# A change to a kernel

A Trainium2 kernel in raw Bass. Each change is traced through the code before it is run; then its result is given, and at the end why.

## The inputs

From the reference program:

~~~python
kernel_name = 'mk_gnn_ffn_d1_gnn_r8_e90bd3'
~~~

The reference program's inputs, by name, type and shape:

~~~text
x: float32 [1250, 512]
src: int32 [20000]
dst: int32 [20000]
L0_gnn_W_self: float32 [512, 512]
L0_gnn_b_self: float32 [512]
L0_gnn_W_neigh: float32 [512, 512]
L0_gnn_b_neigh: float32 [512]
L0_gnn_ln_gamma: float32 [512]
L0_gnn_ln_beta: float32 [512]
L0_ffn_router_w: float32 [64, 512]
L0_ffn_w1: float32 [256, 512]
L0_ffn_b1: float32 [256]
L0_ffn_w2: float32 [512, 256]
L0_ffn_b2: float32 [512]
~~~

## The kernel

This version passes the check below.

~~~python
import numpy as np
import concourse.bass as bass
from concourse import mybir
from contextlib import ExitStack
N_NODES, N_EDGES, DIM, FFN, EXPERTS, CAPACITY = 1250, 20000, 512, 256, 64, 512
LN_EPS = 1e-5
ROWS = 125
TILES = N_NODES // ROWS
PAIRS = TILES // 2
KC = DIM // 128
FC = FFN // 128
GROUP = 25
GROUPS = N_NODES // GROUP
PER_TILE = ROWS // GROUP
FIFTHS = 5
FIFTH = N_NODES // FIFTHS
ALIGN = 16
WINDOW = 512
WCHUNKS = WINDOW // 128
STARTS = N_EDGES // ALIGN - WINDOW // ALIGN + 1
SAMPLES = N_EDGES // ALIGN // ROWS
ECHUNKS = -(-N_EDGES // 128)
EFULL = N_EDGES // 128
SH, SW, SG, SF = 64.0, 256.0, 64.0, 16.0
def gnn_ffn(nc, x, windows, src, dst, w_neigh_t, w_self_t, b_neigh, b_self, gamma, beta,
            router_t, w1_t, b1, w2_t, b2, out):
    f32, f16, i32, u32 = mybir.dt.float32, mybir.dt.float16, mybir.dt.int32, mybir.dt.uint32
    ALU, ACT, AX = mybir.AluOpType, mybir.ActivationFunctionType, mybir.AxisListType
    with ExitStack() as ctx:
        def sb(name, shape, dt=f32):
            return ctx.enter_context(nc.sbuf_tensor(name, shape, dt))
        def bank(name):
            return ctx.enter_context(nc.psum_tensor(name, [128, 512], f32))
        def sem(name):
            return ctx.enter_context(nc.semaphore(name))
        x_all = sb("x_all", [ROWS, TILES, DIM])
        h_all = sb("h_all", [ROWS, TILES, DIM])
        s_all = sb("s_all", [ROWS, TILES, DIM])
        g_hi = sb("g_hi", [ROWS, TILES, DIM], f16)
        g_lo = sb("g_lo", [ROWS, TILES, DIM], f16)
        adj_flat = sb("adj", [ROWS, TILES * N_NODES], f16)
        adj = adj_flat[:, :].rearrange("p (t n) -> p t n", t=TILES)
        wn_raw = sb("wn_raw", [128, KC, DIM])
        ws_raw = sb("ws_raw", [128, KC, DIM])
        w1_raw = sb("w1_raw", [128, KC, FFN])
        wr_raw = sb("wr_raw", [128, KC, EXPERTS])
        w2_raw = sb("w2_raw", [128, FC, DIM])
        wn_hi, wn_lo = sb("wn_hi", [128, KC, DIM], f16), sb("wn_lo", [128, KC, DIM], f16)
        ws_hi, ws_lo = sb("ws_hi", [128, KC, DIM], f16), sb("ws_lo", [128, KC, DIM], f16)
        w1_hi, w1_lo = sb("w1_hi", [128, KC, FFN], f16), sb("w1_lo", [128, KC, FFN], f16)
        wr_hi, wr_lo = sb("wr_hi", [128, KC, EXPERTS], f16), sb("wr_lo", [128, KC, EXPERTS], f16)
        w2_hi, w2_lo = sb("w2_hi", [128, FC, DIM], f16), sb("w2_lo", [128, FC, DIM], f16)
        bneigh = sb("bneigh", [ROWS, DIM])
        bself = sb("bself", [ROWS, DIM])
        gam = sb("gam", [ROWS, DIM])
        bet = sb("bet", [ROWS, DIM])
        b2_bc = sb("b2_bc", [ROWS, DIM])
        b1_col = sb("b1_col", [128, FC])
        ident = sb("ident", [128, 128])
        iota = sb("iota", [128, N_NODES + 1], f16)
        earlier = sb("earlier", [ROWS, ROWS], f16)
        ones = sb("ones", [ROWS, ROWS], f16)
        onesf = sb("onesf", [128, 1])
        minus_half = sb("minus_half", [ROWS, 2])
        dst_all = sb("dst_all", [ROWS, N_EDGES // ROWS], i32)
        samples = sb("samples", [ROWS, SAMPLES])
        bounds = sb("bounds", [ROWS, GROUPS])
        below_sum = sb("below_sum", [ROWS, GROUPS])
        start_f = sb("start_f", [GROUPS, 1])
        start_u = sb("start_u", [GROUPS, 1], u32)
        base_col = sb("base_col", [GROUPS, 1])
        n_valid = sb("n_valid", [GROUPS, 1])
        missed = sb("missed", [1, 1], i32)
        key_col = sb("key_col", [128, 2, WCHUNKS, GROUPS])
        hot_row_flat = sb("hot_row", [128, PER_TILE * WCHUNKS * ROWS], f16)
        hot_col_flat = sb("hot_col", [128, PER_TILE * WCHUNKS * FIFTH], f16)
        hot_row = hot_row_flat[:, :].rearrange("p (q c r) -> p q c r", q=PER_TILE, c=WCHUNKS)
        hot_col = hot_col_flat[:, :].rearrange("p (q c r) -> p q c r", q=PER_TILE, c=WCHUNKS)
        count_stage = sb("count_stage", [ROWS, PER_TILE, FIFTH], f16)
        stats = sb("stats", [ROWS, 2, 6])
        mv = sb("mv", [ROWS, 2, 2])
        rstd = sb("rstd", [ROWS, 2, 1])
        ve = sb("ve", [ROWS, 2, 1])
        hT_hi, hT_lo = sb("hT_hi", [128, 2, KC, ROWS], f16), sb("hT_lo", [128, 2, KC, ROWS], f16)
        g_f = sb("g_f", [ROWS, 2, DIM])
        stats1, mv1 = sb("stats1", [ROWS, 2, 6]), sb("mv1", [ROWS, 2, 2])
        stats2, mv2 = sb("stats2", [ROWS, 2, 6]), sb("mv2", [ROWS, 2, 2])
        ve1, rstd1 = sb("ve1", [ROWS, 2, 1]), sb("rstd1", [ROWS, 2, 1])
        ve2, rstd2 = sb("ve2", [ROWS, 2, 1]), sb("rstd2", [ROWS, 2, 1])
        deg = sb("deg", [ROWS, 2, 1])
        inv_deg = sb("inv_deg", [ROWS, 2, 1])
        relu_in = wn_raw[0:ROWS, 0:2, :]
        x1 = wn_raw[0:ROWS, 2:4, :]
        n1 = ws_raw[0:ROWS, 0:2, :]
        n1g = ws_raw[0:ROWS, 2:4, :]
        xn = g_f[:, :, :]
        xT_hi, xT_lo = sb("xT_hi", [128, KC, 2, ROWS], f16), sb("xT_lo", [128, KC, 2, ROWS], f16)
        scratch = adj_flat[0:GROUPS, :]
        def edge_words(first, rows, dt):
            part = scratch[:, 2 * WINDOW * first:2 * WINDOW * (first + rows)].bitcast(dt)
            return part.rearrange("p (a b) -> p a b", a=rows) if rows > 1 else part
        win_i = edge_words(0, 2, i32).rearrange("p a b -> p (a b)")
        win = edge_words(2, 2, f32)
        keys = edge_words(4, 2, f32)
        below = adj_flat[:, 18 * WINDOW:18 * WINDOW + 2 * GROUPS * SAMPLES].bitcast(f32).rearrange(
            "p (g s) -> p g s", g=GROUPS)
        local, valid, fifth = edge_words(6, 1, f32), edge_words(7, 1, f32), edge_words(8, 1, f32)
        hot_words = hot_row_flat[:, :]
        hid = hot_words[:, 0:4 * FC * ROWS].bitcast(f32).rearrange("p (f n) -> p f n", f=FC)
        hid_hi = hot_words[:, 4 * FC * ROWS:6 * FC * ROWS].rearrange("p (f n) -> p f n", f=FC)
        hid_lo = hot_words[:, 6 * FC * ROWS:8 * FC * ROWS].rearrange("p (f n) -> p f n", f=FC)
        logits = sb("logits", [ROWS, 2, EXPERTS])
        top = sb("top", [ROWS, 2])
        shifted = sb("shifted", [ROWS, 2, EXPERTS])
        expd = sb("expd", [ROWS, 2, EXPERTS])
        esum = sb("esum", [ROWS, 2])
        rsum = sb("rsum", [ROWS, 2])
        probs = sb("probs", [ROWS, 2, EXPERTS])
        best = sb("best", [ROWS, 2, 8])
        best_at = sb("best_at", [ROWS, 2, 8], u32)
        best_f = sb("best_f", [ROWS, 2, 8])
        first_hot = sb("first_hot", [ROWS, 2, EXPERTS], f16)
        chosen = sb("chosen", [ROWS, 2, EXPERTS], f16)
        chosen_sum = sb("chosen_sum", [ROWS, EXPERTS], f16)
        chosen_p = sb("chosen_p", [ROWS, 2, EXPERTS])
        kept_p = sb("kept_p", [ROWS, 2, EXPERTS])
        gate = sb("gate", [ROWS, 2, 1])
        gate_s = sb("gate_s", [ROWS, 2, 1])
        hot_words = hot_col_flat[0:ROWS, :]
        b2g = hot_words[:, 0:4 * DIM].bitcast(f32).rearrange("p (u n) -> p u n", u=2)
        x2b = hot_words[:, 4 * DIM:8 * DIM].bitcast(f32).rearrange("p (u n) -> p u n", u=2)
        p_T, p_G, p_S, p_A0, p_A1, p_R, p_D, p_P = [bank(n) for n in
            ("p_T", "p_G", "p_S", "p_A0", "p_A1", "p_R", "p_D", "p_P")]
        p_A = [p_A0, p_A1]
        p_N = [p_G, p_S]
        p_H, p_Y = p_A0, p_A1
        dst_in, win_in, bias_in, w1_in, wr_in, w2_in, wn_in, ws_in = [sem(n) for n in
            ("dst_in", "win_in", "bias_in", "w1_in", "wr_in", "w2_in", "wn_in", "ws_in")]
        x_in = [sem(f"x_in{t}") for t in range(TILES)]
        const_step, const_done = sem("const_step"), sem("const_done")
        below_done, start_counted, start_done = sem("below_done"), sem("start_counted"), sem("start_done")
        keys_done, keys_turned, key_cols_done = sem("keys_done"), sem("keys_turned"), sem("key_cols_done")
        missed_counted, missed_done = sem("missed_counted"), sem("missed_done")
        w_hi_done, w_lo_done = sem("w_hi_done"), sem("w_lo_done")
        dve_step, pool_step = sem("dve_step"), sem("pool_step")
        var_done, rstd_done, h_done, xb_done = sem("var_done"), sem("rstd_done"), sem("h_done"), sem("xb_done")
        hT_made, hT_hi_done, hT_lo_done = sem("hT_made"), sem("hT_hi_done"), sem("hT_lo_done")
        g_made, g_f_done, g_hi_done, g_lo_done = sem("g_made"), sem("g_f_done"), sem("g_hi_done"), sem("g_lo_done")
        s_made, s_raw_done, s_done = sem("s_made"), sem("s_raw_done"), sem("s_done")
        hot_done, counts_made, counts_staged = sem("hot_done"), sem("counts_made"), sem("counts_staged")
        counts_moved = [sem(f"counts_moved{q}") for q in range(PER_TILE)]
        neigh_made, deg_read, neigh_read = sem("neigh_made"), sem("deg_read"), sem("neigh_read")
        var1_done, rstd1_done, n1_done, x2_done = sem("var1_done"), sem("rstd1_done"), sem("n1_done"), sem("x2_done")
        var2_done, rstd2_done, xn_done = sem("var2_done"), sem("rstd2_done"), sem("xn_done")
        xT_made, xT_hi_done, xT_lo_done = sem("xT_made"), sem("xT_hi_done"), sem("xT_lo_done")
        logits_made, logits_read, shifted_done, exp_done = (sem("logits_made"), sem("logits_read"),
                                                           sem("shifted_done"), sem("exp_done"))
        chosen_done, sum_done, pos_made, gate_done = sem("chosen_done"), sem("sum_done"), sem("pos_made"), sem("gate_done")
        hid_made, gelu_done, hid_done = sem("hid_made"), sem("gelu_done"), sem("hid_done")
        y_made, x2b_done, out_done, stored = sem("y_made"), sem("x2b_done"), sem("out_done"), sem("stored")
        block = ctx.enter_context(nc.Block())
        @block.sync
        def _(sp):
            sp.dma_start(dst_all[:, :], dst.rearrange("(p k) -> p k", p=ROWS)).then_inc(dst_in, 16)
            def load_x(t):
                sp.dma_start(x_all[:, t, :], x[t * ROWS:(t + 1) * ROWS, :]).then_inc(x_in[t], 16)
            load_x(0)
            sp.dma_start(wn_raw[:, :, :], w_neigh_t.rearrange("(k p) n -> p k n", p=128)).then_inc(wn_in, 16)
            load_x(1)
            sp.dma_start(ws_raw[:, :, :], w_self_t.rearrange("(k p) n -> p k n", p=128)).then_inc(ws_in, 16)
            load_x(2)
            for row, to in ((b_neigh, bneigh), (b_self, bself), (beta, bet), (gamma, gam), (b2, b2_bc)):
                sp.dma_start(to[:, :], row.partition_broadcast(ROWS)).then_inc(bias_in, 16)
            for t in range(3, 5):
                load_x(t)
            sp.dma_start(w1_raw[:, :, :], w1_t.rearrange("(k p) n -> p k n", p=128)).then_inc(w1_in, 16)
            sp.dma_start(wr_raw[:, :, :], router_t.rearrange("(k p) n -> p k n", p=128)).then_inc(wr_in, 16)
            sp.dma_start(w2_raw[:, :, :], w2_t.rearrange("(k p) n -> p k n", p=128)).then_inc(w2_in, 16)
            sp.dma_start(b1_col[:, :], b1[:, :]).then_inc(w1_in, 16)
            for t in range(5, TILES):
                load_x(t)
            for t in range(TILES):
                for q in range(PER_TILE):
                    sp.wait_ge(counts_staged, PER_TILE * t + q + 1)
                    for f in range(FIFTHS):
                        sp.dma_start(adj[GROUP * q:GROUP * (q + 1), t, FIFTH * f:FIFTH * (f + 1)],
                                     count_stage[GROUP * f:GROUP * (f + 1), q, :]).then_inc(counts_moved[q], 16)
            for i in range(TILES):
                sp.wait_ge(out_done, i + 1)
                sp.dma_start(out[i * ROWS:(i + 1) * ROWS, :], s_all[:, i, :]).then_inc(stored, 16)
            sp.wait_ge(stored, 16 * TILES)
        @block.gpsimd
        def _(pool):
            steps = [0]
            def chain(ins):
                steps[0] += 1
                ins.then_inc(pool_step, 1)
                pool.wait_ge(pool_step, steps[0])
            pool.iota(bounds[:, :], [[GROUP, GROUPS]], base=0, channel_multiplier=0,
                      allow_small_or_imprecise_dtypes=True).then_inc(const_done, 1)
            pool.memset(minus_half[:, :], -0.5).then_inc(const_done, 1)
            pool.memset(onesf[:, :], 1.0).then_inc(const_done, 1)
            chain(pool.memset(ident[:, :], 0.0))
            pool.affine_select(out=ident[:, :], in_=ident[:, :], compare_op=ALU.not_equal, fill=1.0, base=0,
                               pattern=[[-1, 128]], channel_multiplier=1).then_inc(const_done, 1)
            pool.iota(base_col[:, :], [[0, 1]], base=0, channel_multiplier=GROUP,
                      allow_small_or_imprecise_dtypes=True).then_inc(const_done, 1)
            pool.wait_ge(const_done, 5)
            def inv_std(var_sem, rstd_sem, mean_var, v_e, r, t):
                pool.wait_ge(var_sem, t + 1)
                chain(pool.tensor_scalar(v_e[:, t % 2, :], mean_var[:, t % 2, 1:2], LN_EPS, None, ALU.add))
                pool.tensor_tensor(r[:, t % 2, :], v_e[:, t % 2, :], minus_half[:, 0:1], ALU.pow).then_inc(rstd_sem, 1)
            inv_std(var_done, rstd_done, mv, ve, rstd, 0)
            pool.iota(iota[:, :], [[1, N_NODES + 1]], base=0, channel_multiplier=0,
                      allow_small_or_imprecise_dtypes=True).then_inc(const_done, 1)
            pool.wait_ge(start_done, 1)
            pool.indirect_dma_start(win_i, None, windows[:, :],
                                    bass.IndirectOffsetOnAxis(start_u[:, 0:1], 0)).then_inc(win_in, 16)
            inv_std(var_done, rstd_done, mv, ve, rstd, 1)
            chain(pool.memset(ones[:, :], 1.0))
            pool.affine_select(out=earlier[:, :], in_=ones[:, :], compare_op=ALU.is_gt, fill=0.0, base=0,
                               pattern=[[1, ROWS]], channel_multiplier=-1).then_inc(const_done, 1)
            pool.memset(chosen_sum[:, :], 0.0).then_inc(const_done, 1)
            pool.wait_ge(bias_in, 80)
            for t in range(TILES):
                if t + 2 < TILES:
                    inv_std(var_done, rstd_done, mv, ve, rstd, t + 2)
                pool.wait_ge(h_done, t + 1)
                pool.tensor_tensor(x_all[:, t, :], x_all[:, t, :], bet[:, :], ALU.add).then_inc(xb_done, 1)
                pool.wait_ge(g_hi_done, t + 1)
                pool.tensor_tensor(g_lo[:, t, :], g_f[:, t % 2, :], g_hi[:, t, :], ALU.subtract).then_inc(g_lo_done, 1)
                pool.wait_ge(s_raw_done, t + 1)
                pool.tensor_tensor(s_all[:, t, :], s_all[:, t, :], bself[:, :], ALU.add).then_inc(s_done, 1)
            def gnn_out(i):
                pool.wait_ge(n1_done, i + 1)
                chain(pool.tensor_tensor(n1g[:, i % 2, :], n1[:, i % 2, :], gam[:, :], ALU.mult))
                pool.tensor_tensor(x_all[:, i, :], n1g[:, i % 2, :], x_all[:, i, :], ALU.add).then_inc(x2_done, 1)
            def gated_bias(i):
                pool.wait_ge(gate_done, i // 2 + 1)
                if i >= 2:
                    pool.wait_ge(out_done, i - 1)
                chain(pool.tensor_scalar(b2g[:, i % 2, :], b2_bc[:, :], gate[:, i % 2, :], None, ALU.mult))
                pool.tensor_tensor(x2b[:, i % 2, :], b2g[:, i % 2, :], x_all[:, i, :], ALU.add).then_inc(x2b_done, 1)
            for j in range(-1, PAIRS + 1):
                a = 2 * (j + 1)
                if j >= 1:
                    gated_bias(2 * j - 2)
                    gated_bias(2 * j - 1)
                if a < TILES:
                    for i in (a, a + 1):
                        inv_std(var1_done, rstd1_done, mv1, ve1, rstd1, i)
                        gnn_out(i)
                        inv_std(var2_done, rstd2_done, mv2, ve2, rstd2, i)
        @block.scalar
        def _(act):
            def split_hi(raw, hi, into):
                act.activation(hi[:], raw[:], ACT.Copy, scale=SW).then_inc(w_hi_done, 1)
            act.wait_ge(wn_in, 16)
            split_hi(wn_raw, wn_hi, 0)
            def stage_counts(g):
                t, q = divmod(g, PER_TILE)
                act.wait_ge(counts_made, g + 1)
                if t >= 1:
                    act.wait_ge(counts_moved[q], 16 * FIFTHS * t)
                act.activation(count_stage[:, q, :], p_A[g % 2][0:ROWS, 0:FIFTH], ACT.Copy).then_inc(counts_staged, 1)
            for t in range(TILES + 1):
                g0 = PER_TILE * (t - 1)
                if t < TILES:
                    act.wait_ge(hT_made, t + 1)
                    if t >= 2:
                        act.wait_ge(s_made, t - 1)
                    act.activation(hT_hi[:, t % 2, :, :], p_T[:, 0:KC * ROWS], ACT.Copy, scale=SH).then_inc(hT_hi_done, 1)
                if t == 0:
                    act.wait_ge(ws_in, 16)
                    split_hi(ws_raw, ws_hi, 1)
                if t >= 1:
                    stage_counts(g0)
                    stage_counts(g0 + 1)
                if t < TILES:
                    act.wait_ge(g_f_done, t + 1)
                    act.activation(g_hi[:, t, :], g_f[:, t % 2, :], ACT.Copy).then_inc(g_hi_done, 1)
                if t >= 1:
                    stage_counts(g0 + 2)
                    stage_counts(g0 + 3)
                if t < TILES:
                    act.wait_ge(s_made, t + 1)
                    act.activation(s_all[:, t, :], p_S[0:ROWS, :], ACT.Copy, scale=1.0 / (SH * SW)).then_inc(s_raw_done, 1)
                if t >= 1:
                    stage_counts(g0 + 4)
                if t == 2:
                    act.wait_ge(w1_in, 32)
                    split_hi(w1_raw, w1_hi, 2)
                if t == 3:
                    act.wait_ge(wr_in, 16)
                    split_hi(wr_raw, wr_hi, 3)
                if t == 4:
                    act.wait_ge(w2_in, 16)
                    split_hi(w2_raw, w2_hi, 4)
            for j in range(PAIRS):
                for i in (2 * j, 2 * j + 1):
                    act.wait_ge(xT_made, i + 1)
                    if j >= 1:
                        act.wait_ge(hid_made, j)
                    act.activation(xT_hi[:, :, i % 2, :], p_T[:, 0:KC * ROWS].rearrange("p (k n) -> p k n", k=KC),
                                   ACT.Copy, scale=SH).then_inc(xT_hi_done, 1)
                act.wait_ge(shifted_done, j + 1)
                act.activation(expd[:, :, :], shifted[:, :, :], ACT.Exp).then_inc(exp_done, 1)
                act.wait_ge(hid_made, j + 1)
                if j >= 1:
                    act.wait_ge(hid_done, j)
                for k in range(FC):
                    ins = act.activation(hid[:, k, :], p_H[:, 2 * ROWS * k:2 * ROWS * (k + 1)], ACT.Gelu,
                                         bias=b1_col[:, k:k + 1], scale=1.0 / (SH * SW))
                ins.then_inc(gelu_done, 1)
        @block.tensor
        def _(pe):
            def products(bank_ap, pairs_, n_chunks, made):
                for k in range(n_chunks):
                    for m, (a, b) in enumerate(pairs_):
                        ins = pe.matmul(bank_ap, a(k), b(k), start=(k == 0 and m == 0),
                                        stop=(k == n_chunks - 1 and m == len(pairs_) - 1))
                if made is not None:
                    ins.then_inc(made, 1)
            def turn_h(t):
                pe.wait_ge(h_done, t + 1)
                if t >= 1:
                    pe.wait_ge(hT_lo_done, t)
                for k in range(KC):
                    ins = pe.transpose(p_T[:, ROWS * k:ROWS * (k + 1)], h_all[:, t, 128 * k:128 * (k + 1)],
                                       ident[0:ROWS, 0:ROWS])
                ins.then_inc(hT_made, 1)
            def h_times(t, w_hi, w_lo, bank_, made):
                products(bank_[0:ROWS, :], [(lambda k: hT_hi[:, t % 2, k, :], lambda k: w_hi[:, k, :]),
                                            (lambda k: hT_hi[:, t % 2, k, :], lambda k: w_lo[:, k, :]),
                                            (lambda k: hT_lo[:, t % 2, k, :], lambda k: w_hi[:, k, :])], KC, made)
            def count(g):
                q = g % PER_TILE
                pe.wait_ge(hot_done, g + 1)
                if g >= 2:
                    pe.wait_ge(counts_staged, g - 1)
                for c in range(WCHUNKS):
                    ins = pe.matmul(p_A[g % 2][0:ROWS, 0:FIFTH], hot_row[:, q, c, :], hot_col[:, q, c, :],
                                    start=(c == 0), stop=(c == WCHUNKS - 1))
                ins.then_inc(counts_made, 1)
            pe.wait_ge(const_done, 5)
            pe.wait_ge(below_done, 1)
            pe.matmul(p_R[0:GROUPS, 0:1], below_sum[:, :], onesf[0:ROWS, :], start=True, stop=True).then_inc(start_counted, 1)
            for t in range(TILES + 1):
                g0 = PER_TILE * (t - 1)
                if t < TILES:
                    turn_h(t)
                if t >= 1:
                    count(g0)
                    count(g0 + 1)
                if t < TILES:
                    if t == 0:
                        pe.wait_ge(w_lo_done, 1)
                    pe.wait_ge(hT_lo_done, t + 1)
                    if t >= 1:
                        pe.wait_ge(g_f_done, t)
                    h_times(t, wn_hi, wn_lo, p_G, g_made)
                if t >= 1:
                    count(g0 + 2)
                    count(g0 + 3)
                if t < TILES:
                    if t == 0:
                        pe.wait_ge(w_lo_done, 2)
                    if t >= 1:
                        pe.wait_ge(s_raw_done, t)
                    h_times(t, ws_hi, ws_lo, p_S, s_made)
                if t >= 1:
                    count(g0 + 4)
                if t == 0:
                    pe.wait_ge(keys_done, 1)
                    for n in range(2 * WCHUNKS):
                        kind, c = divmod(n, WCHUNKS)
                        ins = pe.transpose(p_R[:, GROUPS * n:GROUPS * (n + 1)], keys[:, kind, 128 * c:128 * (c + 1)],
                                           ident[0:GROUPS, 0:GROUPS])
                    ins.then_inc(keys_turned, 1)
                    pe.matmul(p_D[0:1, 0:1], n_valid[:, :], onesf[0:GROUPS, :], start=True, stop=True).then_inc(missed_counted, 1)
            for q in range(PER_TILE):
                pe.wait_ge(counts_moved[q], 16 * FIFTHS * TILES)
            pe.wait_ge(g_lo_done, TILES)
            pe.wait_ge(w_lo_done, 5)
            pe.wait_ge(const_done, 8)
            pe.wait_ge(missed_done, 1)
            def neighbours(i):
                src_tile = slice(ROWS * i, ROWS * (i + 1))
                if i < 2:
                    pe.wait_ge(s_raw_done, TILES)
                else:
                    pe.wait_ge(neigh_read, i - 1)
                if i >= 1:
                    pe.wait_ge(deg_read, i)
                for b in range(TILES):
                    pe.matmul(p_N[i % 2][0:ROWS, :], adj[:, b, src_tile], g_hi[:, b, :], start=(b == 0), stop=False)
                    pe.matmul(p_N[i % 2][0:ROWS, :], adj[:, b, src_tile], g_lo[:, b, :], start=False, stop=(b == TILES - 1))
                    ins = pe.matmul(p_D[0:ROWS, i % 2:i % 2 + 1], adj[:, b, src_tile], ones[:, 0:1],
                                    start=(b == 0), stop=(b == TILES - 1))
                ins.then_inc(neigh_made, 1)
            def turn_xn(i):
                pe.wait_ge(xn_done, i + 1)
                if i >= 1:
                    pe.wait_ge(xT_lo_done, i)
                for k in range(KC):
                    ins = pe.transpose(p_T[:, ROWS * k:ROWS * (k + 1)], xn[:, i % 2, 128 * k:128 * (k + 1)],
                                       ident[0:ROWS, 0:ROWS])
                ins.then_inc(xT_made, 1)
            def route(j):
                pe.wait_ge(xT_lo_done, 2 * j + 2)
                if j >= 1:
                    pe.wait_ge(logits_read, j)
                for u in range(2):
                    products(p_R[0:ROWS, EXPERTS * u:EXPERTS * (u + 1)],
                             [(lambda k: xT_hi[:, k, u, :], lambda k: wr_hi[:, k, :]),
                              (lambda k: xT_hi[:, k, u, :], lambda k: wr_lo[:, k, :]),
                              (lambda k: xT_lo[:, k, u, :], lambda k: wr_hi[:, k, :])], KC,
                             logits_made if u == 1 else None)
            def hidden(j):
                if j >= 1:
                    pe.wait_ge(gelu_done, j)
                for f in range(FC):
                    cols = slice(128 * f, 128 * (f + 1))
                    products(p_H[:, 2 * ROWS * f:2 * ROWS * (f + 1)],
                             [(lambda k: w1_hi[:, k, cols], lambda k: xT_hi[:, k, :, :]),
                              (lambda k: w1_hi[:, k, cols], lambda k: xT_lo[:, k, :, :]),
                              (lambda k: w1_lo[:, k, cols], lambda k: xT_hi[:, k, :, :])], KC,
                             hid_made if f == FC - 1 else None)
            def positions(j):
                pe.wait_ge(chosen_done, j + 1)
                if j >= 1:
                    pe.wait_ge(sum_done, j)
                    pe.wait_ge(gate_done, j)
                for u in range(2):
                    to = p_P[0:ROWS, EXPERTS * u:EXPERTS * (u + 1)]
                    pe.matmul(to, ones[:, :], chosen_sum[:, :], start=True, stop=False)
                    if u == 1:
                        pe.matmul(to, ones[:, :], chosen[:, 0, :], start=False, stop=False)
                    ins = pe.matmul(to, earlier[:, :], chosen[:, u, :], start=False, stop=True)
                ins.then_inc(pos_made, 1)
            def ffn_out(i):
                u = i % 2
                pe.wait_ge(hid_done, i // 2 + 1)
                if i >= 1:
                    pe.wait_ge(out_done, i)
                tok = slice(ROWS * u, ROWS * (u + 1))
                products(p_Y[0:ROWS, :], [(lambda k: hid_hi[:, k, tok], lambda k: w2_hi[:, k, :]),
                                          (lambda k: hid_hi[:, k, tok], lambda k: w2_lo[:, k, :]),
                                          (lambda k: hid_lo[:, k, tok], lambda k: w2_hi[:, k, :])], FC, y_made)
            for j in range(-1, PAIRS + 1):
                a, b, c = 2 * (j + 1), 2 * j, 2 * (j - 1)
                if a < TILES:
                    neighbours(a)
                if c >= 0:
                    positions(j - 1)
                if 0 <= b < TILES:
                    turn_xn(b)
                if c >= 0:
                    ffn_out(c)
                if a < TILES:
                    neighbours(a + 1)
                if 0 <= b < TILES:
                    turn_xn(b + 1)
                if c >= 0:
                    ffn_out(c + 1)
                if 0 <= b < TILES:
                    route(j)
                    hidden(j)
        @block.vector
        def _(dve):
            steps = [0]
            def chain(ins):
                steps[0] += 1
                ins.then_inc(dve_step, 1)
                dve.wait_ge(dve_step, steps[0])
            def ts(o, i, s1, s2, op0, op1=None):
                return dve.tensor_scalar(o, i, s1, s2, op0) if op1 is None else dve.tensor_scalar(o, i, s1, s2, op0, op1)
            def stt(o, i0, s, i1, op0, op1):
                return dve.scalar_tensor_tensor(out=o, in0=i0, scalar=s, in1=i1, op0=op0, op1=op1)
            def statistics(src_ap, st, m, done):
                chain(dve.bn_stats(st, src_ap))
                dve.bn_aggr(m, st).then_inc(done, 1)
            def stats_x(t):
                dve.wait_ge(x_in[t], 16)
                if t >= 2:
                    dve.wait_ge(rstd_done, t - 1)
                    dve.wait_ge(h_done, t - 1)
                statistics(x_all[:, t, :], stats[:, t % 2, :], mv[:, t % 2, :], var_done)
            def norm_x(t):
                dve.wait_ge(var_done, t + 1)
                dve.wait_ge(rstd_done, t + 1)
                ts(h_all[:, t, :], x_all[:, t, :], mv[:, t % 2, 0:1], rstd[:, t % 2, :],
                   ALU.subtract, ALU.mult).then_inc(h_done, 1)
            def split_lo(raw, hi, lo, n):
                dve.wait_ge(w_hi_done, n + 1)
                stt(lo[:], raw[:], SW, hi[:], ALU.mult, ALU.subtract).then_inc(w_lo_done, 1)
            dve.wait_ge(dst_in, 16)
            dve.wait_ge(const_done, 5)
            chain(dve.tensor_copy(samples[:, :], dst_all[:, ::ALIGN]))
            chain(dve.tensor_tensor(below[:, :, :], samples[:, :].unsqueeze(1).broadcast_to([ROWS, GROUPS, SAMPLES]),
                                    bounds[:, :].unsqueeze(2).broadcast_to([ROWS, GROUPS, SAMPLES]), ALU.is_lt))
            dve.tensor_reduce(below_sum[:, :], below[:, :, :], AX.X, ALU.add).then_inc(below_done, 1)
            stats_x(0)
            dve.wait_ge(start_counted, 1)
            chain(ts(start_f[:, :], p_R[0:GROUPS, 0:1], -1.0, 0.0, ALU.add, ALU.max))
            ts(start_u[:, :], start_f[:, :], float(STARTS - 1), None, ALU.min).then_inc(start_done, 1)
            norm_x(0)
            split_lo(wn_raw, wn_hi, wn_lo, 0)
            stats_x(1)
            def edge_keys():
                g25 = base_col[:, 0:1]
                dve.wait_ge(win_in, 16)
                chain(dve.tensor_copy(win[:, :, :], win_i.rearrange("p (a b) -> p a b", a=2)))
                s_, d_ = win[:, 0, :], win[:, 1, :]
                chain(ts(local, d_, g25, None, ALU.subtract))
                chain(ts(valid, local, 0.0, None, ALU.is_ge))
                chain(stt(valid, local, float(GROUP), valid, ALU.is_lt, ALU.mult))
                chain(dve.tensor_reduce(n_valid[:, :], valid, AX.X, ALU.add))
                chain(ts(fifth, s_, float(FIFTH), None, ALU.is_ge))
                for f in range(2, FIFTHS):
                    chain(stt(fifth, s_, float(FIFTH * f), fifth, ALU.is_ge, ALU.add))
                chain(stt(keys[:, 1, :], fifth, -float(FIFTH), s_, ALU.mult, ALU.add))
                chain(stt(local, fifth, float(GROUP), local, ALU.mult, ALU.add))
                stt(keys[:, 0, :], local, 1.0, valid, ALU.add, ALU.mult).then_inc(keys_done, 1)
                dve.wait_ge(keys_turned, 1)
                dve.tensor_copy(key_col[:, :, :, :], p_R[:, 0:2 * WCHUNKS * GROUPS].rearrange(
                    "p (a c g) -> p a c g", a=2, c=WCHUNKS)).then_inc(key_cols_done, 1)
                dve.wait_ge(missed_counted, 1)
                ts(missed[:, :], p_D[0:1, 0:1], -1.0, float(N_EDGES), ALU.mult, ALU.add).then_inc(missed_done, 1)
                dve.wait_ge(key_cols_done, 1)
            def one_hots(g):
                q = g % PER_TILE
                if g >= PER_TILE:
                    dve.wait_ge(counts_made, g - PER_TILE + 1)
                for c in range(WCHUNKS):
                    ts(hot_row[:, q, c, :], iota[:, 1:1 + ROWS], key_col[:, 0, c, g:g + 1], None, ALU.is_equal)
                    ins = ts(hot_col[:, q, c, :], iota[:, 0:FIFTH], key_col[:, 1, c, g:g + 1], None, ALU.is_equal)
                ins.then_inc(hot_done, 1)
            for t in range(TILES):
                g0 = PER_TILE * t
                dve.wait_ge(hT_hi_done, t + 1)
                stt(hT_lo[:, t % 2, :, :].rearrange("p k n -> p (k n)"), p_T[:, 0:KC * ROWS], SH,
                    hT_hi[:, t % 2, :, :].rearrange("p k n -> p (k n)"), ALU.mult, ALU.subtract).then_inc(hT_lo_done, 1)
                if t == 0:
                    split_lo(ws_raw, ws_hi, ws_lo, 1)
                    dve.wait_ge(bias_in, 80)
                    chain(ts(bneigh[:, :], bneigh[:, :], SG, None, ALU.mult))
                else:
                    one_hots(g0)
                dve.wait_ge(g_made, t + 1)
                if t >= 2:
                    dve.wait_ge(g_lo_done, t - 1)
                stt(g_f[:, t % 2, :], p_G[0:ROWS, :], SG / (SH * SW), bneigh[:, :], ALU.mult, ALU.add).then_inc(g_f_done, 1)
                if t == 0:
                    norm_x(1)
                    stats_x(2)
                    edge_keys()
                    dve.wait_ge(const_done, 6)
                    one_hots(0)
                one_hots(g0 + 1)
                one_hots(g0 + 2)
                if t > 0 and t + 2 < TILES:
                    stats_x(t + 2)
                if t > 0 and t + 1 < TILES:
                    norm_x(t + 1)
                one_hots(g0 + 3)
                one_hots(g0 + 4)
                if t == 2:
                    split_lo(w1_raw, w1_hi, w1_lo, 2)
                if t == 3:
                    split_lo(wr_raw, wr_hi, wr_lo, 3)
                if t == 4:
                    split_lo(w2_raw, w2_hi, w2_lo, 4)
            dve.wait_ge(s_done, TILES)
            dve.wait_ge(const_done, 8)
            def combine(i):
                u = i % 2
                dve.wait_ge(neigh_made, i + 1)
                ts(deg[:, u, :], p_D[0:ROWS, u:u + 1], 1.0, SG, ALU.max, ALU.mult).then_inc(deg_read, 1)
                dve.wait_ge(deg_read, i + 1)
                chain(dve.reciprocal(inv_deg[:, u, :], deg[:, u, :]))
                stt(relu_in[:, u, :], p_N[u][0:ROWS, :], inv_deg[:, u, :], s_all[:, i, :], ALU.mult, ALU.add).then_inc(neigh_read, 1)
                dve.wait_ge(neigh_read, i + 1)
                chain(stt(x1[:, u, :], relu_in[:, u, :], 0.0, h_all[:, i, :], ALU.max, ALU.add))
                statistics(x1[:, u, :], stats1[:, u, :], mv1[:, u, :], var1_done)
            def norm_1(i):
                u = i % 2
                dve.wait_ge(rstd1_done, i + 1)
                if i >= 2:
                    dve.wait_ge(x2_done, i - 1)
                ts(n1[:, u, :], x1[:, u, :], mv1[:, u, 0:1], rstd1[:, u, :], ALU.subtract, ALU.mult).then_inc(n1_done, 1)
            def stats_2(i):
                dve.wait_ge(x2_done, i + 1)
                statistics(x_all[:, i, :], stats2[:, i % 2, :], mv2[:, i % 2, :], var2_done)
            def norm_2(i):
                u = i % 2
                dve.wait_ge(rstd2_done, i + 1)
                if i >= 2:
                    dve.wait_ge(xT_made, i - 1)
                ts(xn[:, u, :], x_all[:, i, :], mv2[:, u, 0:1], rstd2[:, u, :], ALU.subtract, ALU.mult).then_inc(xn_done, 1)
            def xT_low(i):
                dve.wait_ge(xT_hi_done, i + 1)
                stt(xT_lo[:, :, i % 2, :], p_T[:, 0:KC * ROWS].rearrange("p (k n) -> p k n", k=KC), SH,
                    xT_hi[:, :, i % 2, :], ALU.mult, ALU.subtract).then_inc(xT_lo_done, 1)
            def wide(ap):
                return ap.unsqueeze(2).broadcast_to([ROWS, 2, EXPERTS])
            def softmax_in(j):
                dve.wait_ge(logits_made, j + 1)
                ts(logits[:, :, :], p_R[0:ROWS, 0:2 * EXPERTS].rearrange("p (u e) -> p u e", u=2),
                   1.0 / (SH * SW), None, ALU.mult).then_inc(logits_read, 1)
                dve.wait_ge(logits_read, j + 1)
                chain(dve.tensor_reduce(top[:, :], logits[:, :, :], AX.X, ALU.max))
                dve.tensor_tensor(shifted[:, :, :], logits[:, :, :], wide(top[:, :]), ALU.subtract).then_inc(shifted_done, 1)
            def choose(j):
                dve.wait_ge(exp_done, j + 1)
                chain(dve.tensor_reduce(esum[:, :], expd[:, :, :], AX.X, ALU.add))
                chain(dve.reciprocal(rsum[:, :], esum[:, :]))
                chain(dve.tensor_tensor(probs[:, :, :], expd[:, :, :], wide(rsum[:, :]), ALU.mult))
                for u in range(2):
                    chain(dve.max(best[:, u, :], probs[:, u, :]))
                    chain(dve.max_index(best_at[:, u, :], best[:, u, :], probs[:, u, :]))
                chain(dve.tensor_copy(best_f[:, :, :], best_at[:, :, :]))
                if j >= 1:
                    dve.wait_ge(sum_done, j)
                for u in range(2):
                    chain(ts(first_hot[:, u, :], iota[0:ROWS, 0:EXPERTS], best_f[:, u, 0:1], None, ALU.is_equal))
                for u in range(2):
                    ins = stt(chosen[:, u, :], iota[0:ROWS, 0:EXPERTS], best_f[:, u, 1:2], first_hot[:, u, :],
                              ALU.is_equal, ALU.add)
                ins.then_inc(chosen_done, 1)
                dve.wait_ge(chosen_done, j + 1)
                dve.tensor_tensor(chosen_p[:, :, :], probs[:, :, :], chosen[:, :, :], ALU.mult)
            def gates(j):
                dve.wait_ge(pos_made, j + 1)
                chain(stt(kept_p[:, :, :], p_P[0:ROWS, 0:2 * EXPERTS].rearrange("p (u e) -> p u e", u=2), float(CAPACITY),
                          chosen_p[:, :, :], ALU.is_lt, ALU.mult))
                if j >= 1:
                    dve.wait_ge(x2b_done, 2 * j)
                chain(dve.tensor_reduce(gate[:, :, :], kept_p[:, :, :], AX.X, ALU.add))
                ts(gate_s[:, :, :], gate[:, :, :], 1.0 / (SF * SW), None, ALU.mult).then_inc(gate_done, 1)
                chain(dve.tensor_tensor(chosen_sum[:, :], chosen_sum[:, :], chosen[:, 0, :], ALU.add))
                dve.tensor_tensor(chosen_sum[:, :], chosen_sum[:, :], chosen[:, 1, :], ALU.add).then_inc(sum_done, 1)
            def split_hidden(j):
                dve.wait_ge(gelu_done, j + 1)
                if j >= 1:
                    dve.wait_ge(y_made, 2 * j)
                chain(ts(hid_hi[:, :, :], hid[:, :, :], SF, None, ALU.mult))
                stt(hid_lo[:, :, :], hid[:, :, :], SF, hid_hi[:, :, :], ALU.mult, ALU.subtract).then_inc(hid_done, 1)
            def result(i):
                u = i % 2
                dve.wait_ge(y_made, i + 1)
                dve.wait_ge(gate_done, i // 2 + 1)
                dve.wait_ge(x2b_done, i + 1)
                stt(s_all[:, i, :], p_Y[0:ROWS, :], gate_s[:, u, :], x2b[:, u, :], ALU.mult, ALU.add).then_inc(out_done, 1)
            for j in range(-1, PAIRS + 1):
                a, b, c = 2 * (j + 1), 2 * j, 2 * (j - 1)
                if c >= 0:
                    gates(j - 1)
                if 0 <= b < TILES:
                    xT_low(b)
                if c >= 0:
                    result(c)
                if a < TILES:
                    combine(a)
                if 0 <= b < TILES:
                    xT_low(b + 1)
                if a < TILES:
                    norm_1(a)
                if c >= 0:
                    result(c + 1)
                if a < TILES:
                    stats_2(a)
                    combine(a + 1)
                if 0 <= b < TILES:
                    softmax_in(j)
                if a < TILES:
                    norm_2(a)
                    norm_1(a + 1)
                if 0 <= b < TILES:
                    choose(j)
                if a < TILES:
                    stats_2(a + 1)
                if 0 <= b < TILES:
                    split_hidden(j)
                if a < TILES:
                    norm_2(a + 1)
def kernel(**inputs):
    import concourse.bacc as _bacc
    from concourse.bass_utils import run_bass_kernel_spmd as _run
    src = np.ascontiguousarray(inputs["src"])
    dst = np.ascontiguousarray(inputs["dst"])
    span = WINDOW // ALIGN
    windows = np.concatenate([np.reshape(e, (N_EDGES // ALIGN, ALIGN))[k:k + STARTS]
                              for e in (src, dst) for k in range(span)], axis=1)
    arrays_in = [
        ("x", inputs["x"]), ("windows", windows), ("src", src), ("dst", dst),
        ("w_neigh_t", inputs["L0_gnn_W_neigh"].T), ("w_self_t", inputs["L0_gnn_W_self"].T),
        ("b_neigh", inputs["L0_gnn_b_neigh"]), ("b_self", inputs["L0_gnn_b_self"]),
        ("gamma", inputs["L0_gnn_ln_gamma"]), ("beta", inputs["L0_gnn_ln_beta"]),
        ("router_t", inputs["L0_ffn_router_w"].T), ("w1_t", inputs["L0_ffn_w1"].T), ("b1", np.reshape(inputs["L0_ffn_b1"], (FC, 128)).T),
        ("w2_t", inputs["L0_ffn_w2"].T), ("b2", inputs["L0_ffn_b2"]),
    ]
    nc = _bacc.Bacc("TRN2", target_bir_lowering=False, num_devices=1)
    arrays, args = {}, []
    for name, a in arrays_in:
        a = np.ascontiguousarray(a)
        arrays[f"in_{name}"] = a
        args.append(nc.dram_tensor(f"in_{name}", a.shape, mybir.dt.from_np(a.dtype), kind="ExternalInput").ap())
    args.append(nc.dram_tensor("result", (N_NODES, DIM), mybir.dt.float32, kind="ExternalOutput").ap())
    gnn_ffn(nc, *args)
    r = _run(nc, [arrays], core_ids=[0])
    return r.results[0]["result"]
~~~

## The check

Each version is built for the chip and then run in the instruction-level simulator with its race detector on. The run must end, and the outputs must be finite and agree with the reference within bounds. A version can fail by a data race, a semaphore race, a deadlock, NaN or inf, wrong values, a read of memory that it has not written, or a refusal by the build. The simulator fills memory that was never written with NaN and refuses most reads of bytes that still belong to an earlier tile.

## Change 1, to the kernel above

~~~diff
--- before.py
+++ after.py
@@ -19,8 +19,8 @@
 WCHUNKS = WINDOW // 128
 STARTS = N_EDGES // ALIGN - WINDOW // ALIGN + 1
 SAMPLES = N_EDGES // ALIGN // ROWS
-ECHUNKS = -(-N_EDGES // 128)
-EFULL = N_EDGES // 128
+ECHUNKS = N_EDGES // ROWS
+SRC_PARTS = [(0, 500), (500, 500), (1000, 250)]
 SH, SW, SG, SF = 64.0, 256.0, 64.0, 16.0
 def gnn_ffn(nc, x, windows, src, dst, w_neigh_t, w_self_t, b_neigh, b_self, gamma, beta,
             router_t, w1_t, b1, w2_t, b2, out):
@@ -63,6 +63,7 @@
         onesf = sb("onesf", [128, 1])
         minus_half = sb("minus_half", [ROWS, 2])
         dst_all = sb("dst_all", [ROWS, N_EDGES // ROWS], i32)
+        src_all = sb("src_all", [ROWS, N_EDGES // ROWS], i32)
         samples = sb("samples", [ROWS, SAMPLES])
         bounds = sb("bounds", [ROWS, GROUPS])
         below_sum = sb("below_sum", [ROWS, GROUPS])
@@ -105,6 +106,16 @@
         below = adj_flat[:, 18 * WINDOW:18 * WINDOW + 2 * GROUPS * SAMPLES].bitcast(f32).rearrange(
             "p (g s) -> p g s", g=GROUPS)
         local, valid, fifth = edge_words(6, 1, f32), edge_words(7, 1, f32), edge_words(8, 1, f32)
+        wn_room = wn_raw[:, :, :].rearrange("p k n -> p (k n)")
+        ws_room = ws_raw[:, :, :].rearrange("p k n -> p (k n)")
+        all_counts = wn_room[0:ROWS, 0:N_NODES]
+        all_src_hot = wn_room[0:ROWS, N_NODES:N_NODES + N_NODES // 2].bitcast(f16)
+        all_dst_hot = wn_room[0:ROWS, 1880:1944].bitcast(f16)[:, 0:ROWS]
+        rest = ws_room[0:ROWS, 0:N_NODES // 2].bitcast(f16)
+        all_src = ws_room[0:ROWS, 640:640 + ECHUNKS]
+        all_dst = ws_room[0:ROWS, 800:800 + ECHUNKS]
+        all_deg = ws_room[0:ROWS, 960:960 + TILES]
+        all_inv_deg = ws_room[0:ROWS, 976:976 + TILES]
         hot_words = hot_row_flat[:, :]
         hid = hot_words[:, 0:4 * FC * ROWS].bitcast(f32).rearrange("p (f n) -> p f n", f=FC)
         hid_hi = hot_words[:, 4 * FC * ROWS:6 * FC * ROWS].rearrange("p (f n) -> p f n", f=FC)
@@ -134,6 +145,7 @@
         p_A = [p_A0, p_A1]
         p_N = [p_G, p_S]
         p_H, p_Y = p_A0, p_A1
+        src_in = sem("src_in")
         dst_in, win_in, bias_in, w1_in, wr_in, w2_in, wn_in, ws_in = [sem(n) for n in
             ("dst_in", "win_in", "bias_in", "w1_in", "wr_in", "w2_in", "wn_in", "ws_in")]
         x_in = [sem(f"x_in{t}") for t in range(TILES)]
@@ -158,10 +170,16 @@
         chosen_done, sum_done, pos_made, gate_done = sem("chosen_done"), sem("sum_done"), sem("pos_made"), sem("gate_done")
         hid_made, gelu_done, hid_done = sem("hid_made"), sem("gelu_done"), sem("hid_done")
         y_made, x2b_done, out_done, stored = sem("y_made"), sem("x2b_done"), sem("out_done"), sem("stored")
+        gen_ready, gen_src_hot, gen_deg_made, gen_deg_added = (sem("gen_ready"), sem("gen_src_hot"),
+                                                               sem("gen_deg_made"), sem("gen_deg_added"))
+        gen_zeroed, gen_hot, gen_made, gen_added = sem("gen_zeroed"), sem("gen_hot"), sem("gen_made"), sem("gen_added")
+        gen_adj_done, gen_rest_done, gen_moved_on = sem("gen_adj_done"), sem("gen_rest_done"), sem("gen_moved_on")
+        gen_fix_made, gen_fix_added = sem("gen_fix_made"), sem("gen_fix_added")
         block = ctx.enter_context(nc.Block())
         @block.sync
         def _(sp):
             sp.dma_start(dst_all[:, :], dst.rearrange("(p k) -> p k", p=ROWS)).then_inc(dst_in, 16)
+            sp.dma_start(src_all[:, :], src.rearrange("(p k) -> p k", p=ROWS)).then_inc(src_in, 16)
             def load_x(t):
                 sp.dma_start(x_all[:, t, :], x[t * ROWS:(t + 1) * ROWS, :]).then_inc(x_in[t], 16)
             load_x(0)
@@ -182,9 +200,8 @@
             for t in range(TILES):
                 for q in range(PER_TILE):
                     sp.wait_ge(counts_staged, PER_TILE * t + q + 1)
-                    for f in range(FIFTHS):
-                        sp.dma_start(adj[GROUP * q:GROUP * (q + 1), t, FIFTH * f:FIFTH * (f + 1)],
-                                     count_stage[GROUP * f:GROUP * (f + 1), q, :]).then_inc(counts_moved[q], 16)
+                    sp.dma_start(adj[GROUP * q:GROUP * (q + 1), t, :].rearrange("p (f n) -> p f n", f=FIFTHS),
+                                 count_stage[:, q, :]).then_inc(counts_moved[q], 16)
             for i in range(TILES):
                 sp.wait_ge(out_done, i + 1)
                 sp.dma_start(out[i * ROWS:(i + 1) * ROWS, :], s_all[:, i, :]).then_inc(stored, 16)
@@ -261,7 +278,7 @@
                 t, q = divmod(g, PER_TILE)
                 act.wait_ge(counts_made, g + 1)
                 if t >= 1:
-                    act.wait_ge(counts_moved[q], 16 * FIFTHS * t)
+                    act.wait_ge(counts_moved[q], 16 * t)
                 act.activation(count_stage[:, q, :], p_A[g % 2][0:ROWS, 0:FIFTH], ACT.Copy).then_inc(counts_staged, 1)
             for t in range(TILES + 1):
                 g0 = PER_TILE * (t - 1)
@@ -342,6 +359,28 @@
                     ins = pe.matmul(p_A[g % 2][0:ROWS, 0:FIFTH], hot_row[:, q, c, :], hot_col[:, q, c, :],
                                     start=(c == 0), stop=(c == WCHUNKS - 1))
                 ins.then_inc(counts_made, 1)
+            def general_counts():
+                with pe.Fori(0, ECHUNKS) as c:
+                    pe.wait_ge(gen_src_hot, c + 1)
+                    for i in range(TILES):
+                        ins = pe.matmul(p_R[0:ROWS, i:i + 1], all_src_hot[:, ROWS * i:ROWS * (i + 1)], ones[:, 0:1],
+                                        start=True, stop=True)
+                    ins.then_inc(gen_deg_made, 1)
+                with pe.Fori(0, TILES) as b:
+                    with pe.Fori(0, ECHUNKS) as c:
+                        pe.wait_ge(gen_hot, b * ECHUNKS + c + 1)
+                        for (at, n), to in zip(SRC_PARTS, (p_A0, p_A1, p_S)):
+                            ins = pe.matmul(to[0:ROWS, 0:n], all_dst_hot, all_src_hot[:, at:at + n], start=True, stop=True)
+                        ins.then_inc(gen_made, 1)
+                    pe.wait_ge(gen_rest_done, b + 1)
+                    for i in range(TILES):
+                        pe.wait_ge(gen_fix_added, b * TILES + i)
+                        src_tile = rest[:, ROWS * i:ROWS * (i + 1)]
+                        pe.matmul(p_G[0:ROWS, :], src_tile, g_hi[:, bass.ds(b, 1), :], start=True, stop=False)
+                        pe.matmul(p_G[0:ROWS, :], src_tile, g_lo[:, bass.ds(b, 1), :], start=False, stop=True)\
+                            .then_inc(gen_fix_made, 1)
+                pe.wait_ge(gen_adj_done, TILES)
+                pe.wait_ge(gen_fix_added, TILES * TILES)
             pe.wait_ge(const_done, 5)
             pe.wait_ge(below_done, 1)
             pe.matmul(p_R[0:GROUPS, 0:1], below_sum[:, :], onesf[0:ROWS, :], start=True, stop=True).then_inc(start_counted, 1)
@@ -379,11 +418,15 @@
                     ins.then_inc(keys_turned, 1)
                     pe.matmul(p_D[0:1, 0:1], n_valid[:, :], onesf[0:GROUPS, :], start=True, stop=True).then_inc(missed_counted, 1)
             for q in range(PER_TILE):
-                pe.wait_ge(counts_moved[q], 16 * FIFTHS * TILES)
+                pe.wait_ge(counts_moved[q], 16 * TILES)
             pe.wait_ge(g_lo_done, TILES)
             pe.wait_ge(w_lo_done, 5)
             pe.wait_ge(const_done, 8)
             pe.wait_ge(missed_done, 1)
+            pe.wait_ge(s_raw_done, TILES)
+            n_missed = pe.value_load(missed[0:1, 0:1], min_val=0, max_val=N_EDGES)
+            with pe.If(n_missed > 0):
+                general_counts()
             def neighbours(i):
                 src_tile = slice(ROWS * i, ROWS * (i + 1))
                 if i < 2:
@@ -520,13 +563,14 @@
                 for f in range(2, FIFTHS):
                     chain(stt(fifth, s_, float(FIFTH * f), fifth, ALU.is_ge, ALU.add))
                 chain(stt(keys[:, 1, :], fifth, -float(FIFTH), s_, ALU.mult, ALU.add))
-                chain(stt(local, fifth, float(GROUP), local, ALU.mult, ALU.add))
+                chain(stt(local, local, float(FIFTHS), fifth, ALU.mult, ALU.add))
                 stt(keys[:, 0, :], local, 1.0, valid, ALU.add, ALU.mult).then_inc(keys_done, 1)
                 dve.wait_ge(keys_turned, 1)
                 dve.tensor_copy(key_col[:, :, :, :], p_R[:, 0:2 * WCHUNKS * GROUPS].rearrange(
                     "p (a c g) -> p a c g", a=2, c=WCHUNKS)).then_inc(key_cols_done, 1)
                 dve.wait_ge(missed_counted, 1)
                 ts(missed[:, :], p_D[0:1, 0:1], -1.0, float(N_EDGES), ALU.mult, ALU.add).then_inc(missed_done, 1)
+                dve.wait_ge(missed_done, 1)
                 dve.wait_ge(key_cols_done, 1)
             def one_hots(g):
                 q = g % PER_TILE
@@ -573,6 +617,52 @@
                     split_lo(w2_raw, w2_hi, w2_lo, 4)
             dve.wait_ge(s_done, TILES)
             dve.wait_ge(const_done, 8)
+            def general_counts():
+                for q in range(PER_TILE):
+                    dve.wait_ge(counts_moved[q], 16 * TILES)
+                dve.wait_ge(src_in, 16)
+                dve.wait_ge(w_lo_done, 5)
+                dve.tensor_copy(all_src, src_all[:, :]).then_inc(gen_ready, 1)
+                ts(all_dst, dst_all[:, :], 1.0, None, ALU.add).then_inc(gen_ready, 1)
+                dve.memset(all_deg, 0.0).then_inc(gen_ready, 1)
+                dve.wait_ge(gen_ready, 3)
+                with dve.Fori(0, ECHUNKS) as c:
+                    ts(all_src_hot, iota[0:ROWS, 0:N_NODES], all_src[:, bass.ds(c, 1)], None, ALU.is_equal)\
+                        .then_inc(gen_src_hot, 1)
+                    dve.wait_ge(gen_deg_made, c + 1)
+                    dve.tensor_tensor(all_deg, all_deg, p_R[0:ROWS, 0:TILES], ALU.add).then_inc(gen_deg_added, 1)
+                    dve.wait_ge(gen_deg_added, c + 1)
+                ts(all_deg, all_deg, 1.0, SG, ALU.max, ALU.mult).then_inc(gen_ready, 1)
+                dve.wait_ge(gen_ready, 4)
+                dve.reciprocal(all_inv_deg, all_deg).then_inc(gen_ready, 1)
+                dve.wait_ge(gen_ready, 5)
+                with dve.Fori(0, TILES) as b:
+                    dve.memset(all_counts, 0.0).then_inc(gen_zeroed, 1)
+                    with dve.Fori(0, ECHUNKS) as c:
+                        ts(all_dst_hot, iota[0:ROWS, 1:1 + ROWS], all_dst[:, bass.ds(c, 1)], None, ALU.is_equal)
+                        ts(all_src_hot, iota[0:ROWS, 0:N_NODES], all_src[:, bass.ds(c, 1)], None, ALU.is_equal)\
+                            .then_inc(gen_hot, 1)
+                        dve.wait_ge(gen_zeroed, b + 1)
+                        dve.wait_ge(gen_made, b * ECHUNKS + c + 1)
+                        for (at, n), part in zip(SRC_PARTS, (p_A0, p_A1, p_S)):
+                            ins = dve.tensor_tensor(all_counts[:, at:at + n], all_counts[:, at:at + n],
+                                                    part[0:ROWS, 0:n], ALU.add)
+                        ins.then_inc(gen_added, 1)
+                        dve.wait_ge(gen_added, b * ECHUNKS + c + 1)
+                    dve.tensor_copy(adj[:, bass.ds(b, 1), :], all_counts.unsqueeze(1)).then_inc(gen_adj_done, 1)
+                    dve.wait_ge(gen_adj_done, b + 1)
+                    dve.tensor_tensor(rest.unsqueeze(1), all_counts.unsqueeze(1), adj[:, bass.ds(b, 1), :],
+                                      ALU.subtract).then_inc(gen_rest_done, 1)
+                    ts(all_dst, all_dst, float(ROWS), None, ALU.subtract).then_inc(gen_moved_on, 1)
+                    dve.wait_ge(gen_moved_on, b + 1)
+                    for i in range(TILES):
+                        dve.wait_ge(gen_fix_made, b * TILES + i + 1)
+                        stt(s_all[:, i, :], p_G[0:ROWS, :], all_inv_deg[:, i:i + 1], s_all[:, i, :], ALU.mult, ALU.add)\
+                            .then_inc(gen_fix_added, 1)
+                        dve.wait_ge(gen_fix_added, b * TILES + i + 1)
+            n_missed = dve.value_load(missed[0:1, 0:1], min_val=0, max_val=N_EDGES)
+            with dve.If(n_missed > 0):
+                general_counts()
             def combine(i):
                 u = i % 2
                 dve.wait_ge(neigh_made, i + 1)
~~~

### Trace

1. The diff, hunk by hunk.
   - Constants: `ECHUNKS` becomes 160, `SRC_PARTS` is new, and the unused `EFULL` goes.
   - `src_all` [125,160] i32 is new.
   - Views over `wn_raw` and `ws_raw`: `all_counts`, `all_src_hot`, `all_dst_hot`, `rest`, `all_src`, `all_dst`, `all_deg`, `all_inv_deg`.
   - Semaphores: `src_in` and thirteen `gen_*`.
   - SP: a load of `src_all`; five DMAs per (t, q) become one with destination [25,5,250] and source [125,250].
   - ACT: the wait on `counts_moved[q]` becomes `16 * t`.
   - PE: `general_counts`, the wait `16 * TILES`, a wait on `s_raw_done`, a `value_load` and an `If`.
   - DVE: the key becomes `5*local + fifth`; a wait on `missed_done`; `general_counts`, a `value_load` and an `If`.

2. Space, in bytes per partition. `x_all`, `h_all`, `s_all` 61440; `g_hi`, `g_lo` 20480; `adj` 25000; raw weights 25600; split weights 25600; biases 10240. That makes 168360. `ident`, `iota`, `earlier`, `ones` and small constants 3534 give 171894. `dst_all`, the sample and bound buffers and `key_col` add about 2700, giving 174594. The hot buffers and `count_stage` add 17500, giving 192094. The `hT` pair, `g_f`, the `xT` pair and statistics add about 12400, giving about 204470. The routing buffers add about 3950, giving about 208420. `src_all` adds 640, giving about 209060. The Trainium skill puts usable space at about 208 KiB, or 212992. About 3.9 KB remain before padding. Small tensors padded to 32 bytes cost roughly 1 KB more, so it still fits. Semaphores rise to about 96, below the 256 on the core, of which some are reserved.

3. Does the new row key agree with the new DMA? `stt(local, local, float(FIFTHS), fifth, ALU.mult, ALU.add)` gives 5l+f. Then `(local + 1) * valid` gives 1..125 for valid edges and 0 otherwise. `iota[:, 1:1 + ROWS]` holds 1..125, so 0 matches no column. The count for local destination l and fifth f lands on PSUM row 5l+f. For l=0, f=0 that is row 0; for l=12, f=3 it is row 63; for l=24, f=4 it is row 124. ACT copies rows unchanged into `count_stage[:, q, :]`.

4. The DMA destination is `adj[GROUP*q:GROUP*(q+1), t, :].rearrange("p (f n) -> p f n", f=FIFTHS)`. Its element order is p, f, n, so flat row 5p+f receives source partition 5p+f. Row 63 goes to partition 12, columns 750:1000, which is right. Both sides hold 31250 elements. On both sides dim 0 steps whole partitions and later dims stay inside a row, which obeys the partition rule for SBUF-side DMA patterns. The shapes [25,5,250] and [125,250] differ in rank. Whether the builder demands equal shapes for a DMA is not printed and the Trainium skill does not say; it stays as a build risk.

5. Counting the merged DMA. Each (t, q) raises `counts_moved[q]` by 16. At t=0 ACT waits on nothing. In `stage_counts`, group 5t+q waits for 16t: 16 at t=1, 80 at t=5, 144 at t=9. The next DMA on the same q is issued only after `counts_staged`, whose ACT write stands behind that wait. So never are two DMAs in flight on one `counts_moved[q]`, and partial increments cannot mix. The final PE wait is 160 = 16*10. It closes.

6. Does the wider write into `adj` meet the overlaid scratch? The five old DMAs covered the same 25 partitions × 1250 columns in union. The first is issued after `counts_staged` ≥ 1, hence after a count matmul, after `hot_done` 1, and after `edge_keys`, which waited for `keys_turned`, `missed_counted` and `key_cols_done`. `below` was reduced earlier on DVE, and PE used its sum after `below_done`. No reader of the scratch is left.

7. `missed`: DVE writes it with `missed_done` and now waits on `missed_done` before its own load. PE has `pe.wait_ge(missed_done, 1)` before its load. The [1,1] i32 tensor is written once. Its value is 20000 minus the sum of `n_valid`.

8. Is the branch taken? The old version computed `missed` and ignored it, and it passes, so on those inputs the windows must hold essentially every edge. With 400 edges per group on average and a 512 window, zero missed is expected. The counts are integers below 2^24, so fp32 gives exactly 0. Both engines read the same value, so both skip.

9. With the branch skipped, does anything depend on it? Every `gen_*` wait stands inside `general_counts`, so no wait is left unmet. `pe.wait_ge(s_raw_done, TILES)` was already the wait of `neighbours(0)`, and ACT raises it without needing anything later from PE. No cycle forms.

10. `src_all` is loaded with its own `src_in`, which is waited on only in the branch. Nothing else touches those bytes, so no access conflicts. The load is issued early; an unwaited DMA at the end is a small doubt.

11. The branch is still built, so its operands matter.
   - `all_src_hot` covers f32 columns 1250:1875, giving 1250 f16; `all_dst_hot` 1880:1944 gives 128, cut to 125. `all_counts` ends at 1250. All fit in 2048.
   - `rest` ends at 625; `all_src` is 640:800, `all_dst` 800:960, `all_deg` 960:970, `all_inv_deg` 976:986. They are disjoint.
   - Matmul outputs are 500, 500 and 250 columns in separate banks, at most 512; f16 operands share K=125.
   - `g_hi[:, bass.ds(b, 1), :]` is [125,1,512] against [125,512]; `hidden` already uses a multi-dim moving operand against a flat output.
   - DVE instructions take at most one PSUM input, and all operands start at partition 0.
   
   Register-offset pointer scalars such as `all_src[:, bass.ds(c, 1)]`, and waits on `b * ECHUNKS + c + 1`, rest on builder behaviour that is not printed.

12. If the branch ran, would its order hold? On the first trip DVE raises `gen_hot` to 1, PE waits for 1, and DVE waits for `gen_made` 1 before reading the banks; at b=9, c=159 all reach 1600. `all_counts` is zeroed under `gen_zeroed`. PE overwrites the banks only after the next `gen_hot`, which follows `gen_added`. The fix waits on `gen_fix_added` of b*10+i before reusing `p_G`. No cycle appears.

13. Weighing: the executed path differs by the key order, the single DMA, two register loads and two skipped branches. The riskiest new access is the reshaping DMA; its values close by row 5p+f, and its reuse of `count_stage` closes by `act.wait_ge(counts_moved[q], 16 * t)`. What remains is a build refusal over the DMA's shapes or a dynamic operand, with no printed line that causes it. The forecast is a pass.

Verdict before the run: it passes the check (chance of passing: 77 in 100).

### Result

The version failed with a semaphore race.

~~~text
SemaphoreRace: The program ends on core 0 but no engine of the core is ordered after these semaphore increments. Wait for each on core 0 before the program ends (a plain Pool drain also waits for Pool's own DMAs):
  semaphore $100 src_in: SP (I-53) (incremented it to 16)
~~~

## Trying a fix

Step 10 found it. The message's $100 `src_in`, raised to 16 by SP (I-53), is the `src_all` load; the skipped branch holds its only wait. Hoisting that wait on DVE before the load of `missed` orders both paths. No other printed DMA semaphore has only a branch wait.

~~~diff
--- before.py
+++ after.py
@@ -621,5 +621,4 @@
                 for q in range(PER_TILE):
                     dve.wait_ge(counts_moved[q], 16 * TILES)
-                dve.wait_ge(src_in, 16)
                 dve.wait_ge(w_lo_done, 5)
                 dve.tensor_copy(all_src, src_all[:, :]).then_inc(gen_ready, 1)
@@ -661,4 +660,5 @@
                             .then_inc(gen_fix_added, 1)
                         dve.wait_ge(gen_fix_added, b * TILES + i + 1)
+            dve.wait_ge(src_in, 16)
             n_missed = dve.value_load(missed[0:1, 0:1], min_val=0, max_val=N_EDGES)
             with dve.If(n_missed > 0):
~~~

DVE now waits for `src_in` at 16 whether or not the branch runs, so the increment has an engine ordered after it. SP issues that load second and behind no wait, so no cycle can form. No space or count changes. The first message came at the program's end and named only `src_in`; wrong values could still show behind it, but the row key 5l+f agrees with the merged DMA. Chance of passing: 91 in 100.

The patched version passed the check.

The run confirms that the unconditional wait on Vector satisfies the check, in the simulator and not on a chip. It cures the fault and keeps every part of the change, but holds Vector for `src_all` even where the branch is skipped. By the message, a wait at the end of the Sync stream, after `sp.wait_ge(stored, 16 * TILES)`, would serve as well, provided that the branch kept its own wait on Vector, since the branch reads `src_all`. The first run's message shows the branch skipped, so the pass shows that `general_counts()` builds and nothing of how it runs.

## Why change 1 failed

The rule comes from the message: every DMA's increment needs an engine ordered after it before the program ends, on whichever path is taken. Before the change no DMA read `src`, and the kernel had no runtime branch, so each load's wait always ran.

On a chip (not run) no skipped-path instruction reads `src_all`, so the output would not suffer. The effect of an increment still in flight at the end was not tested.

The trace in hindsight. Step 10 had the place and let it go. It closed on "no access conflicts" and left "an unwaited DMA at the end is a small doubt". It tested the bytes and not the semaphore, although the check names a semaphore race among the ways to fail.

Steps 8 and 9 had already supplied the rest: the branch is skipped, and every wait inside it is skipped too. Step 9 asked whether a wait is left unmet and whether a cycle forms, not whether an increment is left unwaited. The Sync stream's own ending, `sp.wait_ge(stored, 16 * TILES)`, shows the care that `src_in` lacked; the patched version supplies it on Vector.

Step 13 then dropped the doubt and ranked a build refusal as the remaining risk, which neither run bore out. Its list of how the executed path differs also leaves out the new `src_all` load, which runs whether or not the branch is taken.

The count in step 1 holds: the diff creates four, four, three and two `gen_*` semaphores, which is thirteen. Step 2's conclusion that the buffers fit holds as well, since the version was built and run.

To carry over. When a change leaves a DMA's semaphore increment outside a runtime branch and the only wait for it inside that branch, trace the skipped path to the end of the program and check that some engine is still ordered after the increment.
